# A change to a kernel

A Trainium2 kernel in raw Bass. Each change is traced through the code before it is run; then its result is given, and at the end why.

## The inputs

From the reference program:

~~~python
kernel_name = 'mk_hybrid_d2_jaxref_r8_8602c6'
~~~

The reference program's inputs, by name, type and shape:

~~~text
L0_attn_a_x: float32 [1, 2048, 128]
L0_attn_a_Wq: float32 [128, 512]
L0_attn_a_Wk: float32 [128, 512]
L0_attn_a_Wv: float32 [128, 128]
L0_attn_a_Wg: float32 [128, 128]
L0_attn_a_Wgk1: float32 [128, 16]
L0_attn_a_Wgk2: float32 [16, 512]
L0_attn_a_bgk2: float32 [512]
L0_attn_a_Wo: float32 [128, 128]
L0_attn_a_gnw: float32 [32]
L0_attn_b_Lambda: float32 [64]
L0_attn_b_log_dt: float32 [1]
L0_attn_b_B: float32 [64, 128]
L0_attn_b_C: float32 [128, 64]
L0_attn_b_D: float32 [128]
L0_ffn_w1_w: float32 [512, 128]
L0_ffn_w1_s: float32 [512]
L0_ffn_w2_w: float32 [512, 128]
L0_ffn_w2_s: float32 [512]
L0_ffn_h1_w: float32 [512, 512]
L0_ffn_h1_s: float32 [512]
L0_ffn_h2_w: float32 [512, 512]
L0_ffn_h2_s: float32 [512]
L0_ffn_w3_w: float32 [128, 512]
L0_ffn_w3_s: float32 [128]
L1_attn_a_W_dkv: float32 [128, 32]
L1_attn_a_W_uk: float32 [32, 512]
L1_attn_a_W_uv: float32 [32, 512]
L1_attn_a_W_dq: float32 [128, 64]
L1_attn_a_W_uq: float32 [64, 512]
L1_attn_a_W_qr: float32 [64, 256]
L1_attn_a_W_kr: float32 [128, 32]
L1_attn_a_W_out: float32 [512, 128]
L1_attn_a_idx_wq: float32 [128, 256]
L1_attn_a_idx_wk: float32 [128, 64]
L1_attn_a_idx_w: float32 [4]
L1_attn_a_raw_delta: float32 [16]
L1_attn_b_W_q: float32 [128, 128]
L1_attn_b_b_q: float32 [128]
L1_attn_b_W_k: float32 [128, 128]
L1_attn_b_b_k: float32 [128]
L1_attn_b_W_v: float32 [128, 128]
L1_attn_b_b_v: float32 [128]
L1_attn_b_W_o: float32 [128, 128]
L1_attn_b_b_o: float32 [128]
L1_ffn_w_gate: int32 [384, 128]
L1_ffn_w_up: int32 [384, 128]
L1_ffn_w_down: int32 [128, 384]
~~~

## The kernel

This version passes the check below. Parts that the changes do not touch are left out, as marked.

~~~python
from contextlib import ExitStack
import numpy as np
import concourse.bass as bass
from concourse import mybir
F32 = mybir.dt.float32
F32R = mybir.dt.float32r
I32 = mybir.dt.int32
U32 = mybir.dt.uint32
ALU = mybir.AluOpType
ACT = mybir.ActivationFunctionType
P = 128
T = 2048
C = 512
NCH = T // C
NT = T // P
# ... lines 16 to 20 left out
NH, DR, DC, DCQ, DH = 8, 32, 32, 64, 64
# ... lines 22 to 27 left out
GQ = 16
NG = P // GQ
# ... lines 30 to 41 left out
INT_SCALE = float(np.float32(1.0 / 127.0))
# ... lines 43 to 59 left out
    half = DR // 2
# ... lines 61 to 89 left out
class Steps:
# ... lines 91 to 97 left out
    def did(self, ins):
        self.k += 1
        ins.then_inc(self.sem, 1)
        self.eng.wait_ge(self.sem, self.base + self.loop + self.k)
def hybrid_kernel(nc, d, out):
    with ExitStack() as ctx:
# ... lines 104 to 110 left out
        bank = [bank2[i // 2][:, (i % 2) * C:(i % 2) * C + C] for i in range(8)]
# ... lines 112 to 117 left out
        ident, center, mean_col = (load(n) for n in ("ident", "center", "mean_col"))
# ... lines 119 to 173 left out
        S, S_in = [part(P) for _ in range(2)], part(P)
# ... lines 175 to 238 left out
        Muv, Mq = over("Muv", [NH, P], parts=DC), over("Mq", [NH * DC], parts=DCQ)
        assert at[0] <= ARENA_LO
        Pr = [over(f"probs{b}", [KEYS]) for b in range(2)]
        OT = [over(f"attn_out{b}", [NH, P], parts=DC) for b in range(2)]
# ... lines 243 to 249 left out
        i_gated, i_sq, i_sd, i_gate = over("int_gated", [NM2, C]), over("int_sq", [C]), over("int_sd", [C]), over("int_gate", [2, C // 2])
# ... lines 251 to 253 left out
        i_part, lk = over("int_part", [C // 2]), over("lin_keys", [4, P])
        KV_sb, lv = over("lin_keys_x_values", [2 * P]), over("lin_keys_values", [4, 2 * P])
        qf, lq, rd = (place(n, early_offset + 4 * a, shape) for n, a, shape in (
# ... lines 257 to 287 left out
        ln_centered, ln_squared, ln_var, ln_sd, ln_diag, ln_inv, ln_applied = (
            sem("ln_" + n) for n in ("centered", "squared", "var", "sd", "diagonal", "inverse_spread", "applied"))
# ... lines 290 to 325 left out
        gathered = [[sem(f"gathered{b}_{g}") for g in range(NG)] for b in range(2)]
        q_loaded, a_q = sem("queries_loaded"), sem("queries_regrouped")
        v_loaded = [sem(f"local_values_loaded{b}") for b in range(2)]
        (a_gt, a_gts, a_s, a_max, a_exp_s, a_pt, a_pts, a_pv, a_rsum, a_pn, a_otc, a_y, a_x) = (
            sem("attn_" + n) for n in (
                "rows_turned", "rows_rotated", "scores", "max", "probs", "probs_turned",
                "probs_copied", "values", "sum_inverted", "probs_normed", "out_copied", "projected",
                "added"))
# ... lines 334 to 337 left out
        e_up, e_sig, e_a, e_down, e_x, e_kv, e_lk, e_lv, e_KVs, e_KV = (
# ... lines 339 to 346 left out
        PICK_SLOTS = NG * NT - 13
        SLOTS = NG * NT + ATTN_LAG + 4
# ... lines 349 to 369 left out
        UNITS, HALF = 2 * NM2, C // 2
        GROUP_TILES = ((0, 4), (4, 4), (8, 4), (12, 2), (14, 2))
        LASTG = len(GROUP_TILES) - 1
        WHOLE = (("center", 0), ("var", 0), *(("unit", u) for u in range(UNITS)), ("down", 0), ("center", 1), ("var", 1),
                 ("kv", 0), ("kv", 1), ("KV", 0))
        NEXT = (("center", 0), ("var", 0), ("unit", 0), ("unit", 1), ("unit", 2), ("lq", 0), ("down", 0), ("lq", 1),
                ("center", 1), ("var", 1))
        FINAL = (("center", 0), ("var", 0), ("kv", 0), ("unit", 0), ("unit", 1), ("unit", 2), ("lq", 2), ("down", 0),
                 ("center", 1), ("var", 1), ("kv", 1), ("KV", 0))
        TAIL = (WHOLE, WHOLE, WHOLE, NEXT, FINAL)
# ... lines 380 to 385 left out
        def tail_bank(g, k):
            return bank[k % 4] if g == LASTG else bank[(3, 5)[TAIL_STEPS.index((g, k)) % 2]]
        def tail_tokens(g, name, n):
            t0, nt = GROUP_TILES[g]
            if name == "lq":
                return slice(n * C, (n + 1) * C)
            if name == "kv":
                first = (LASTG - 1 if g == LASTG else g)
# ... lines 394 to 430 left out
        GROUPS = NG * NT
        def regroups(s):
            i, at_ = divmod(s - ATTN_LAG, NG)
            i, pair = (i, 3) if at_ == 0 else (i + 1, at_ - 4)
            return (i, pair) if 0 <= i < NT and 0 <= pair < 4 and at_ != NG - 1 else None
        TURN_SLOT = {i: slot_of(i, "turn")[0] for i in range(FRONT, NT)}
        def last_unit_before_turn(i):
            if i < FRONT:
                return UNITS_BEFORE[FRONT] - 1
            issued = [UNITS_BEFORE[k] + u for s in range(TURN_SLOT[i] + 1) for k, what, u in SLOT_STEPS[s] if what == "sum"]
            return max(u for u in issued + [UNITS_BEFORE[FRONT] - 1] if u % 2 == 1)
# ... lines 442 to 447 stand in the diff
        NORMS = ((L_GLA, 0), (L_GLA, 1), (L_FFN0, 0), (L_FFN0, 1), (L_SSM, 0), (L_FFN1, 0), (L_SSM, 1), (L_FFN1, 1),
                 (L_TOPK, 0), (L_TOPK, 1))
        SVC_ACT = {0: ("center", 2), 1: ("columns", 2), 2: ("gate", 1), 3: ("center", 3), 4: ("columns", 3),
                   5: ("squares", 0), 6: ("gate", 2), 8: ("center", 4), 9: ("columns", 4), 10: ("squares", 1),
                   11: ("gate", 3), 12: ("squares", 2), 13: ("center", 5), 14: ("columns", 5)}
        SVC_DVE = {2: ("spread", 2), 5: ("spread", 3), 6: ("turn", 0), 7: ("project", 0), 10: ("spread", 4),
# ... lines 454 to 462 left out
        def _(sp):
# ... lines 464 to 497 left out
            def load_queries(i):
# ... lines 499 to 507 left out
                sp.dma_start(Q_in[2 * DR:ROW], q_lat[i].unsqueeze(1).to_broadcast([DC, 2, NH, P])).then_inc(q_loaded, 16)
            def load_values(i):
# ... lines 510 to 512 left out
                if i >= 2:
                    sp.wait_ge(a_pv, NG * (i - 1))
                for g0, g1 in ((0, LW // GQ), (LW // GQ, NG)) if i == 0 else ((0, NG),):
                    sp.dma_start(Vloc[b][:, g0:g1, :], window_rows(i, g0, g1)).then_inc(v_loaded[b], 16)
# ... lines 517 to 534 left out
            for s in range(SLOTS):
                for c, k in pieces_at(s - 1):
# ... lines 537 to 540 left out
                    elif PIECES[k] == "qp0" and c + 1 < NCH:
                        load_key_rope(c + 1)
                for c, half in turns_at(s - 1):
                    if half % 2 == 1:
                        store_queries(c, half // 2)
                    if half == 3 and c + 1 < NCH:
# ... lines 547 to 555 left out
            with sp.Fori(0, NCH) as c:
                sp.wait_ge(x_ready, X_LIN + NCH + 1 + c)
                sp.dma_start(chunk(out, c), chunk(x, c)).then_inc(stored, 16)
            sp.wait_ge(stored, 16 * NCH)
        @block.gpsimd
        def _(pool):
            steps = Steps(pool, pool_step)
# ... lines 563 to 565 left out
            def gla():
                def out_gate(c):
                    pool.wait_ge(g_gs, c + 1)
                    pool.tensor_tensor(chunk(gate, c), chunk(gate, c), og_sig, ALU.mult).then_inc(g_gate, 1)
# ... lines 570 to 608 left out
            def gather_rows(i, q):
# ... lines 610 to 612 left out
                ).then_inc(gathered[i % 2][q // (GQ // QD)], 16)
            def gather(i):
# ... lines 615 to 617 left out
                for q in range(FIXED // QD + 4 * NM - EARLY_GATHER if i == 0 else 0, P // QD):
                    if i >= 2 and q % (GQ // QD) == 0:
                        pool.wait_ge(a_pv, NG * (i - 2) + q // (GQ // QD) + 1)
# ... lines 621 to 639 left out
        def _(pe):
            def mm(out_, lhsT, rhs, start=True, stop=True, **kw):
                return pe.matmul(out_, lhsT, rhs, start=start, stop=stop, **kw)
            def norm_center(k, r, which=(0, 1)):
                for u in which:
# ... lines 645 to 647 left out
                    mm(bank[4 + u], center[:], chunk(x, 2 * r + u)).then_inc(ln_centered, 1)
# ... lines 649 to 652 left out
            def center_chunk(n, o_):
                pe.wait_ge(x_ready, n + 1)
                mm(o_, center[:], chunk(x, n % 4)).then_inc(ln_centered, 1)
# ... lines 656 to 677 left out
            def gla():
# ... lines 679 to 743 left out
                def tile(i, u):
# ... lines 745 to 782 left out
                    for half in range(2):
# ... lines 784 to 788 left out
                        for h in range(GH):
                            last = mm(bank[3][GDV * h:GDV * h + GDV, lo_:hi_], S[half][:, GDV * h:GDV * h + GDV],
                                      qg[u][:, h, lo_:hi_], start=False, stop=True, tile_position=(0, GDV * h),
                                      skip_group_check=True)
# ... lines 793 to 911 left out
            def merge_weights():
                pe.wait_ge(t_w, 64)
                pe.wait_ge(ln_applied, LN0 + norm_index(L_FFN1, 1) + 2)
                for h in range(NH):
                    mm(bank[4][0:DCQ, h * DC:(h + 1) * DC], WuqT[:, h, :], WukT[:, h, :])
                for h in range(NH):
# ... lines 918 to 933 left out
            def piece(c, k):
# ... lines 935 to 969 left out
                else:
                    pe.wait_ge(t_rawd, c + 1)
                    for j in range(4):
                        last = pe.transpose(o_[:, j * ROW:(j + 1) * ROW], raw[:, j * P:(j + 1) * P], ident[0:ROW, 0:ROW])
# ... lines 974 to 995 left out
            def topk_front():
# ... lines 997 to 1003 left out
                for k in (EARLY + 2, EARLY + 3):
                    piece(0, k)
                for k in range(3):
                    piece(1, k)
                pe.wait_ge(i_idx, 2)
                norm_var(L_TOPK, 1)
# ... lines 1010 to 1015 stand in the diff
                u = UNITS_BEFORE[i] + k
                if k == 0 and i % 4 == 0:
                    pe.wait_ge(t_iqs, 5 * (i * P // C + 1))
                if u >= 2:
                    pe.wait_ge(i_relu, u - 1)
                if u % 2 == 1 and bank7_read[0]:
# ... lines 1022 to 1027 left out
            def index_turn(i):
# ... lines 1029 to 1033 left out
                for tq in range(4):
                    last = mm(turned_rows[JG * tq:JG * tq + JG, :], idx_f, ident[:, tq:P:4],
                              tile_position=(0, JG * tq), skip_group_check=True)
                last.then_inc(i_perm, 1)
            def rows_turn(n):
                i, g = n // NG, n % NG
                if n < FIXED // GQ:
                    pe.wait_ge(fixed_rows, 16 * QD)
                else:
                    gathers = i // 2 + (i % 2 == 1 or g >= FIXED // GQ)
                    pe.wait_ge(gathered[i % 2][g], 16 * GQ // QD * gathers)
                if n >= 1:
                    pe.wait_ge(a_gts, n)
                for j in range(4):
                    last = pe.transpose(bank[2][0:ROW, j * P:(j + 1) * P], G[i % 2][:, gather_place(i, 4 * g + j), :], ident[:])
                last.then_inc(a_gt, 1)
            def scores(n):
                i, g = n // NG, n % NG
                pe.wait_ge(a_gts, n + 1)
                pe.wait_ge(a_q, 4 * i + g // 2 + 1)
                if n % (4 * NG) == 0:
                    pe.wait_ge(t_kl, i * P // C + 1)
                if n >= 3:
                    pe.wait_ge(a_otc, n - 2)
                    if (n - 3) % NG == NG - 1:
                        pe.wait_ge(a_x, (n - 3) // NG + 1)
                s0 = max(i * P + g * GQ - LW, 0)
                sb_, w = score_bank(n), NH * QD
# ... lines 1062 to 1066 left out
            def probs_turn(n):
                pe.wait_ge(a_pn, n + 1)
                pe.transpose(score_bank(n)[:, 0:P], Pr[n % 2][:, 0:P], ident[:])
                pe.transpose(score_bank(n)[0:WIN, P:2 * P], Pr[n % 2][:, P:KEYS], ident[:]).then_inc(a_pt, 1)
            def values(n):
                i, g = n // NG, n % NG
                b, w = i % 2, NH * QD
                if g == 0:
                    pe.wait_ge(v_loaded[b], 16 * (i // 2 + 2 - b))
                pe.wait_ge(a_pts, n + 1)
                o_ = score_bank(n)[0:DC, 2 * P:3 * P]
                mm(o_, Vloc[b][:, g, :], PTl[n % 2], True, False, skip_group_check=True)
                for j in range(4):
# ... lines 1080 to 1090 stand in the diff
                    n = s - ATTN_LAG
                    if 0 <= n + 1 < GROUPS:
                        rows_turn(n + 1)
                    if 0 <= n < GROUPS:
                        scores(n)
                    if 0 <= n - 2 < GROUPS:
                        values(n - 2)
                    for i, what, k in SLOT_STEPS[s]:
                        if what == "sum":
                            index_scores(i, k)
                    for c, k in pieces_at(s):
                        piece(c, k)
                    for c, k in tail_at(s):
# ... lines 1104 to 1109 stand in the diff
                        if what == "turn":
                            index_turn(i)
            def tail_released(g, k):
                (name, n), L = TAIL[g][k], 2 * g + TAIL[g][k][1]
                if name == "center":
                    pe.wait_ge(ln_applied, LN0 + LNT + L + 1)
                elif name == "var":
                    pe.wait_ge(ln_sd, LNT + L + 1)
                elif name == "unit":
                    pe.wait_ge(e_a, UNITS_OF[g] + n + 1)
# ... lines 1120 to 1123 left out
                elif name == "lq":
                    pe.wait_ge(l_qr, n + 1)
                else:
                    pe.wait_ge(e_KV, g + 1)
            def tail_step(g, k):
                (name, n), o_, L = TAIL[g][k], tail_bank(g, k), 2 * g + TAIL[g][k][1]
                tokens = tail_tokens(g, name, n)
                W, before = tokens.stop - tokens.start, TAIL_STEPS.index((g, k)) - 2
                if g == LASTG:
# ... lines 1133 to 1136 left out
                else:
                    bank_released(NCH - 1, NPIECE + before)
                if name == "center":
                    if n == 0:
                        pe.wait_ge(a_x, sum(GROUP_TILES[g]))
                    else:
                        pe.wait_ge(e_x, g + 1)
                    mm(o_[:, 0:W], center[:], x[:, tokens]).then_inc(ln_centered, 1)
                elif name == "var":
                    pe.wait_ge(ln_squared, LNT + L + 1)
                    mm(o_[:, 0:W], ones[:], i_sq[:, 0:W]).then_inc(ln_var, 1)
                elif name == "unit":
                    m, half = divmod(n, W // HALF)
                    some = xn[:, tokens.start + half * HALF:tokens.start + (half + 1) * HALF]
# ... lines 1151 to 1153 left out
                    mm(o_[:, 0:HALF], gate_f[:, m * P:m * P + P], some, skip_group_check=True)
                    mm(o_[:, HALF:C], up_f[:, m * P:m * P + P], some, skip_group_check=True).then_inc(e_up, 1)
                elif name == "down":
                    pe.wait_ge(e_a, UNITS_OF[g] + NM2 * W // HALF)
                    for kk in range(NM2):
                        last = mm(o_[:, 0:W], down_f[:, kk * P:kk * P + P], i_gated[:, kk, 0:W], kk == 0, kk == NM2 - 1)
                    last.then_inc(e_down, 1)
                elif name == "kv":
                    pe.wait_ge(s_lin, N_LIN)
                    pe.wait_ge(ln_applied, LN0 + LNT + 2 * (g - 1 if (g, n) == (LASTG, 0) else g) + 2)
                    for j in range(2):
                        last = mm(o_[:, 2 * P * j:2 * P * (j + 1)], xn[:, tokens.start + j * P:tokens.start + (j + 1) * P],
                                  lWkvT[:], skip_group_check=True)
                    last.then_inc(e_kv, 1)
                elif name == "lq":
# ... lines 1169 to 1177 stand in the diff
                            last = mm(o2, w_, r_, g != LASTG and j == 0, j == 3, skip_group_check=True)
                    last.then_inc(e_KVs, 1)
            def last_chunk():
                pe.wait_ge(a_x, NT)
                pe.wait_ge(a_gts, GROUPS)
                pe.wait_ge(i_relu, UNITS_BEFORE[NT])
                pe.wait_ge(i_idx, NT)
                tail_released(LASTG - 1, len(NEXT) - 2)
# ... lines 1186 to 1191 stand in the diff
                def den(c):
                    pe.wait_ge(l_qf, c + 1)
                    mm(bank[c], KVm[:, 1, :], chunk(qf, c)).then_inc(l_den, 1)
                def merge():
                    pe.wait_ge(l_qr, NCH)
                    mm(bank[4][:, 0:P], KVm[:, 0, :], lWoT[:]).then_inc(l_m, 1)
# ... lines 1198 to 1204 left out
                def centered(c):
# ... lines 1206 to 1208 left out
                    mm(bank[(6, 7, 0, 1)[c]], center[:], chunk(x, c)).then_inc(ln_centered, 1)
# ... lines 1210 to 1216 left out
                def unit(j):
                    c, m = divmod(j, NM2)
                    if j == 0:
                        pe.wait_ge(x_ready, X_LIN + NCH)
# ... lines 1221 to 1230 left out
                def down(c):
                    if c < 2:
                        pe.wait_ge(ln_applied, LN0 + LNF + c + 3)
                    else:
                        pe.wait_ge(x_ready, X_LIN + NCH + c - 1)
# ... lines 1236 to 1246 left out
                for c in range(1, NCH):
# ... lines 1248 to 1261 left out
                for j in range(1, NCH * NM2):
# ... lines 1263 to 1265 left out
                down(NCH - 1)
# ... lines 1267 to 1276 left out
        def _(act):
            steps = Steps(act, act_step)
# ... lines 1279 to 1285 left out
            def inverse_columns(n, o_):
# ... lines 1287 to 1289 left out
                steps.did(fn(sd_col[:, n % 2, :], o_[:, 0:C // P], ACT.Ln, bias=eps_col))
                fn(sd_col[:, n % 2, :], sd_col[:, n % 2, :], ACT.Exp, scale=-0.5).then_inc(ln_sd, 1)
            def gla_rms(c, o_):
# ... lines 1293 to 1296 left out
                fn(o_sd[:, c % 2, :], o_sd[:, c % 2, :], ACT.Exp, scale=-0.5).then_inc(g_rms, 1)
# ... lines 1298 to 1306 left out
            def gla():
# ... lines 1308 to 1314 left out
                def out_gate(c, o_):
# ... lines 1316 to 1319 left out
                    fn(og_sig, o_, ACT.Exp, scale=-1.0).then_inc(g_ogx, 1)
                    act.wait_ge(g_ogx, c + 1)
                    steps.did(fn(og_sig, og_sig, ACT.Ln, bias=one_col))
                    fn(og_sig, og_sig, ACT.Exp, scale=-1.0).then_inc(g_gs, 1)
                def prepare(n, u):
# ... lines 1325 to 1329 left out
                    fn(emG, cum[u], ACT.Exp, scale=-1.0 / 16).then_inc(g_exp, 1)
# ... lines 1331 to 1374 left out
            def norm_spread(k, r, which=(0, 1)):
                if (k, r) != (L_TOPK, 1) and which != (0,):
                    act.preload_act_table_set("natural_log_exp_and_others")
                for u in which:
# ... lines 1379 to 1381 left out
                    fn(own, own, ACT.Exp, scale=-0.5).then_inc(ln_sd, 1)
            def ffn_half(R):
# ... lines 1384 to 1398 left out
                if R == 0:
                    act.wait_ge(s_ssm, N_SSM)
                    fn(a_exp, lam[:], ACT.Exp)
                    fn(a_dt, log_dt[:], ACT.Exp).then_inc(ss_a, 1)
                    act.wait_ge(ss_a, 2)
                    fn(a_dec, a_neg, ACT.Exp, scale=-1.0).then_inc(ss_a, 1)
# ... lines 1405 to 1407 left out
                for q in range(4 * NM):
# ... lines 1409 to 1414 left out
                    fn(f_full[:, q % 4, :], bank[m], ACT.Gelu, scale=sc[:, m:m + 1]).then_inc(f_gelu, 1)
# ... lines 1416 to 1512 left out
            def index_relu(i, k):
# ... lines 1514 to 1520 left out
                if h == 0:
# ... lines 1522 to 1524 left out
                    fn((I_early if i < FRONT else I_s)[:, i % 2, s0:s0 + w], r_, ACT.Copy, scale=iw[:, 0:1]).then_inc(i_first, 1)
            def queries_regroup(i, pair):
                if pair == 0:
                    act.wait_ge(q_loaded, 48 * (i + 1))
                if i >= 1:
                    act.wait_ge(a_s, NG * (i - 1) + 2 * pair + 2)
                for dst, src in ((QL, QL_in), (QG, QG_in)):
                    last = fn(dst[:, 2 * pair:2 * pair + 2, :].rearrange("r g (q h t) -> r (g q) h t", h=NH, t=QD),
                              src[:, :, 2 * GQ * pair:2 * GQ * (pair + 1)]
                              .rearrange("r h (q t) -> r q h t", t=QD), ACT.Copy)
                last.then_inc(a_q, 1)
            def probs(n):
# ... lines 1537 to 1539 left out
                fn(Pr[n % 2], Sm[n % 2], ACT.Exp, scale=-1.0, bias=least[:, n % 2:n % 2 + 1],
                   accum_out=ssum[:, n % 2:n % 2 + 1]).then_inc(a_exp_s, 1)
            def probs_norm(n):
                b = n % 2
                act.wait_ge(a_exp_s, n + 1)
                steps.did(fn(rsum[:, b:b + 1], ssum[:, b:b + 1], ACT.Ln))
                fn(rsum[:, b:b + 1], rsum[:, b:b + 1], ACT.Exp, scale=-1.0).then_inc(a_rsum, 1)
                act.wait_ge(a_rsum, n + 1)
                fn(Pr[n % 2], Pr[n % 2], ACT.Copy, scale=rsum[:, n % 2:n % 2 + 1]).then_inc(a_pn, 1)
            def probs_copy(n):
# ... lines 1550 to 1552 left out
                fn(PTl[n % 2], score_bank(n)[0:WIN, P:2 * P], ACT.Copy)
                fn(PTg[n % 2], score_bank(n)[:, 0:P], ACT.Copy).then_inc(a_pts, 1)
            def out_copy(n):
                i, g = n // NG, n % NG
                act.wait_ge(a_pv, n + 1)
                if n >= 2 * NG and g == 0:
                    act.wait_ge(a_y, i - 1)
                dst = OT[i % 2][:, :, g * GQ:(g + 1) * GQ].rearrange("c h (q t) -> c q h t", t=QD)
                fn(dst, score_bank(n)[0:DC, 2 * P:3 * P].rearrange("c (q h t) -> c q h t", h=NH, t=QD), ACT.Copy)\
                    .then_inc(a_otc, 1)
            def topk():
                for s in range(SLOTS):
                    n = s - ATTN_LAG
                    if 0 <= n - 1 < GROUPS:
                        probs_norm(n - 1)
                    if 0 <= n - 2 < GROUPS:
# ... lines 1569 to 1578 left out
                    if 0 <= n - 1 < GROUPS:
# ... lines 1580 to 1582 left out
                    for c, k in tail_at(s):
                        tail_log(c, k)
                    if 0 <= n < GROUPS:
# ... lines 1586 to 1588 left out
                    for c, k in tail_at(s):
                        tail_gate(c, k)
                    for pair in {2: (0,), 3: (1, 2)}.get(s, ()):
                        queries_regroup(0, pair)
                act.wait_ge(t_store_l, STORES_L * NCH)
                steps.leave(steps.k, 1)
            def tail_step(g, k):
                (name, n), o_, L = TAIL[g][k], tail_bank(g, k), 2 * g + TAIL[g][k][1]
                tokens = tail_tokens(g, name, n)
                W = tokens.stop - tokens.start
                if name == "center":
                    act.wait_ge(ln_centered, LNT + L + 1)
                    if L == 0:
                        act.wait_ge(t_rot, 4 * NCH)
                        act.wait_ge(t_store_q, STORES_Q * NCH)
                        act.wait_ge(t_store_g, STORES_Q * NCH)
# ... lines 1605 to 1607 left out
                elif name == "var":
                    act.wait_ge(ln_var, LNT + L + 1)
                    if L >= 1:
                        act.wait_ge(ln_applied, LN0 + LNT + L)
                    steps.did(fn(i_sd[:, 0:W], o_[:, 0:W], ACT.Ln, scale=1.0 / P, bias=eps_col))
                    fn(i_sd[:, 0:W], i_sd[:, 0:W], ACT.Exp, scale=-0.5).then_inc(ln_sd, 1)
                elif name == "unit":
                    U = UNITS_OF[g] + n
# ... lines 1616 to 1622 stand in the diff
                if TAIL[g][k][0] == "unit":
                    e = i_gate[:, TAIL[g][k][1] % 2, :]
                    steps.did(fn(e, e, ACT.Ln, bias=one_col))
            def tail_gate(g, k):
                if TAIL[g][k][0] == "unit":
                    e = i_gate[:, TAIL[g][k][1] % 2, :]
                    fn(e, e, ACT.Exp, scale=-1.0).then_inc(e_sig, 1)
            def lin_queries(c, o_):
                act.wait_ge(l_q, c + 1)
                if c >= 2:
                    act.wait_ge(l_qf, c - 1)
                fn(lq[:, c % 2, :], o_, ACT.Relu, bias=lbq[:]).then_inc(l_qr, 1)
# ... lines 1635 to 1642 stand in the diff
                    act.wait_ge(l_den, c + 1)
                    steps.did(fn(rd[:, c, :], bank[c], ACT.Ln, bias=eps_lin_col))
                    fn(rd[:, c, :], rd[:, c, :], ACT.Exp, scale=-1.0).then_inc(l_rd, 1)
                def square(c):
                    act.wait_ge(ln_centered, LNF + c + 1)
                    if c >= 2:
                        act.wait_ge(ln_var, LNF + c - 1)
                    fn(f_sq[:, c % 2, :], bank[(6, 7, 0, 1)[c]], ACT.Square).then_inc(ln_squared, 1)
                def spread_inverse(c):
# ... lines 1652 to 1654 left out
                    steps.did(fn(f_sd[:, c % 2, :], bank[2 + c % 2], ACT.Ln, scale=1.0 / P, bias=eps_col))
                    fn(f_sd[:, c % 2, :], f_sd[:, c % 2, :], ACT.Exp, scale=-0.5).then_inc(ln_sd, 1)
# ... lines 1657 to 1667 left out
                for c in range(1, NCH):
# ... lines 1669 to 1677 left out
                for j in range(NCH * NM2):
# ... lines 1679 to 1681 left out
                    fn(f_silu_sb[:, j % 2, :], bank[4 + 2 * (j % 2)], ACT.Silu, scale=INT_SCALE).then_inc(n_silu, 1)
                    if j >= 1:
                        gated_round(j - 1)
                gated_round(NCH * NM2 - 1)
# ... lines 1686 to 1689 left out
            steps.leave(steps.k, 1)
# ... lines 1691 to 1695 left out
        def _(dve):
            v = nc.vector
            steps = Steps(dve, dve_step)
            def diagonal(n):
# ... lines 1700 to 1702 left out
                v.tensor_tensor(inv_diag[:, n % 2, :].rearrange("p (j t) -> p j t", t=P),
                                ident[:].unsqueeze(1).to_broadcast([P, C // P, P]),
                                sd_col[:, n % 2, :].unsqueeze(2).to_broadcast([P, C // P, P]), ALU.mult)\
                    .then_inc(ln_diag, 1)
            def apply_inverse(n, o_):
                dve.wait_ge(ln_inv, n + 1)
                v.tensor_tensor(chunk(xn, n % 4), chunk(xn, n % 4), o_, ALU.mult).then_inc(ln_applied, 1)
            def gla_normed(c, o_):
                dve.wait_ge(g_ort, c + 1)
                v.tensor_tensor(chunk(oT, c), chunk(oT, c), o_, ALU.mult).then_inc(g_on, 1)
            def gla_add(c, o_):
                dve.wait_ge(g_y, c + 1)
                v.tensor_tensor(chunk(x, c), chunk(x, c), o_, ALU.add).then_inc(x_ready, 1)
            def gla_read_out(n):
# ... lines 1717 to 1719 left out
                v.scalar_tensor_tensor(oT[:, tokens], bank[3][:, 0:P], gnw[:], gate[:, tokens], ALU.mult, ALU.mult)\
# ... lines 1721 to 1723 left out
            def gla():
                def bias(m, o_):
                    dve.wait_ge(g_z, m + 1)
                    v.tensor_tensor(zb[m % 2], heads(o_), bgk2[:].unsqueeze(2).to_broadcast([P, GH, P]), ALU.add)\
                        .then_inc(g_zb, 1)
                def cumulate(m):
                    dve.wait_ge(g_ln, m + 1)
                    steps.did(v.scalar_tensor_tensor(decay[m % 2], zb[m % 2], 0.0, decay[m % 2], ALU.min, ALU.subtract))
                    if m >= 2:
                        dve.wait_ge(g_exp, m - 1)
                    v.tensor_tensor_scan(cum[m % 2].rearrange("p h t -> p (h t)"), scan_keep[:],
                                         decay[m % 2].rearrange("p h t -> p (h t)"), 0.0, ALU.mult, ALU.add).then_inc(g_G, 1)
                def scale_k(n):
                    dve.wait_ge(g_exp, n + 1)
                    dve.wait_ge(g_proj, 2 * n + 1)
                    v.tensor_tensor(kI, heads(bank[1]), emG, ALU.mult).then_inc(g_qk, 1)
                def scale_q(n, u):
                    dve.wait_ge(g_proj, 2 * n + 2)
                    v.scalar_tensor_tensor(qg[u], heads(bank[0]), GDK ** -0.5, eG[u], ALU.mult, ALU.mult)\
# ... lines 1743 to 1751 left out
                def tile(i, u):
# ... lines 1753 to 1755 left out
                    v.tensor_tensor(AT, heads(bank[5]), gla_mask[:].unsqueeze(1).to_broadcast([P, GH, P]),
                                    ALU.mult).then_inc(g_AT, 1)
# ... lines 1758 to 1803 left out
            def norm_apply(k, r, which=(0, 1)):
                for u in which:
                    dve.wait_ge(ln_sd, norm_index(k, r) + u + 1)
                    own = chunk(xn, 2 * r + u)
                    v.tensor_tensor(own, bank[4 + u], own, ALU.mult).then_inc(ln_applied, 1)
# ... lines 1809 to 1813 left out
            def merge_weights():
                dve.wait_ge(t_wm, GH + 1)
                v.tensor_copy(Mq.rearrange("q (c h) -> q h c", h=NH), bank[4][0:DCQ, 0:NH * DC].rearrange("q (h c) -> q h c", h=NH)).then_inc(t_wc, 1)
# ... lines 1817 to 1819 left out
            def ffn_half(R):
# ... lines 1821 to 1823 left out
                for j in range(2 * NM):
# ... lines 1825 to 1830 left out
                    v.scalar_tensor_tensor(f_full[:, j % 4, :], bank[2 * (j % 2) + 1], w2s[:, m:m + 1],
                                           f_silu_sb[:, j % 2, :], ALU.mult, ALU.mult).then_inc(f_gated, 1)
# ... lines 1833 to 1874 left out
            def add_down(R, u):
                c = 2 * (R % 2) + u
                dve.wait_ge(f_down, 2 * R + u + 1)
                v.scalar_tensor_tensor(chunk(x, c), bank[6 + u], w3s[:], chunk(x, c), ALU.mult, ALU.add).then_inc(x_ready, 1)
            def ssm_decay():
                dve.wait_ge(ss_a, 1)
                v.tensor_tensor(a_neg, a_exp, a_dt, ALU.mult).then_inc(ss_a, 1)
# ... lines 1882 to 1884 left out
            def ssm_scan(c):
# ... lines 1886 to 1888 left out
                v.tensor_tensor_scan(chunk(states, c), keep, bank[4 + c % 2][0:64, :],
                                     states[:, c * C - 1:c * C] if c else 0.0, ALU.mult, ALU.add).then_inc(ss_x, 1)
            def ssm_direct(c):
                steps.did(v.scalar_tensor_tensor(chunk(x, c), chunk(xn, c), sD[:], chunk(x, c), ALU.mult, ALU.add))
            def ssm_add(c):
                dve.wait_ge(ss_y, c + 1)
                v.tensor_tensor(chunk(x, c), chunk(x, c), bank[6 + c % 2], ALU.add).then_inc(x_ready, 1)
            def piece_end(c, k):
# ... lines 1897 to 1909 left out
                elif name[:2] == "qp":
                    h = int(name[2])
                    dve.wait_ge(t_ln, 3 * c + 2 + h)
                    v.scalar_tensor_tensor(mu[:, h, :], o_, 0.0, mu[:, h, :], ALU.max, ALU.add).then_inc(t_mu, 1)
            def keys_rotate(c):
# ... lines 1915 to 1917 left out
                v.tensor_tensor(KL[0:2 * DR, at_], raw[0:2 * DR, :], key_rope, ALU.mult).then_inc(t_kl, 1)
            def queries_rotate(c, half):
                which, b = divmod(half, 2)
                cos, sin = rope_tab[:, 2 * which, :], rope_tab[:, 2 * which + 1, :]
                f0, f1, op = ((cos, sin, ALU.subtract), (sin, cos, ALU.add))[b]
# ... lines 1923 to 1927 left out
                v.tensor_tensor(rot_tmp[:, 0, :], mu[:, 0, :], f0, ALU.mult)
                steps.did(v.tensor_tensor(rot_tmp[:, 1, :], mu[:, 1, :], f1, ALU.mult))
# ... lines 1930 to 1945 left out
            def topk_front():
# ... lines 1947 to 1958 left out
                steps.leave(steps.k, 1)
            def pick(i, what, k):
# ... lines 1961 to 1963 left out
                if what == "sum":
# ... lines 1965 to 1974 left out
                    v.scalar_tensor_tensor(s_, r_, iw[:, h:h + 1], s_, ALU.mult, ALU.add).then_inc(i_used, 1)
                elif what == "mask":
                    dve.wait_ge(i_used, heads_added(UNITS_BEFORE[i + 1]))
                    if i == 0:
                        steps.did(v.tensor_tensor(sc, sc, index_mask_first[:], ALU.add))
                    else:
                        steps.did(v.tensor_tensor(sc[:, W - P:W], sc[:, W - P:W], index_mask[:], ALU.add))
                elif what == "max":
                    steps.did(v.max(best, sc))
                elif what == "index":
                    steps.did(v.max_index(idx_u[:, 8 * k:8 * k + 8], best, sc))
                elif what == "drop":
                    steps.did(v.match_replace(sc, best, sc, TAKEN))
# ... lines 1988 to 1995 left out
            def rows_rotate(n):
# ... lines 1997 to 1999 left out
                v.tensor_tensor(GT[n % 2].rearrange("r (j p) -> r j p", j=4), bank[2][0:ROW, :].rearrange("r (j p) -> r j p", j=4),
                                rank_rope[:].unsqueeze(1).to_broadcast([ROW, 4, P]), ALU.mult).then_inc(a_gts, 1)
            def row_max(n):
                i, g = n // NG, n % NG
                b = n % 2
                dve.wait_ge(a_s, n + 1)
                if n >= 2:
                    dve.wait_ge(a_exp_s, n - 1)
                mask = score_mask_first if i * P + g * GQ < LW else score_mask
                v.tensor_tensor_reduce(out=Sm[b], in0=score_bank(n)[:, 0:KEYS], in1=mask[:], scale=-SCALE,
                                       scalar=-LOWEST, op0=ALU.add, op1=ALU.min, accum_out=least[:, b:b + 1])\
                    .then_inc(a_max, 1)
# ... lines 2012 to 2018 stand in the diff
                    if 0 <= n + 1 < GROUPS:
                        rows_rotate(n + 1)
                    if 0 <= n - 3 < GROUPS and (n - 3) % NG == NG - 1:
                        add_tile((n - 3) // NG)
                    todo = list(SLOT_STEPS[s])
                    while todo and todo[0][1] != "sum":
                        pick(*todo.pop(0))
                    if 0 <= n < GROUPS:
# ... lines 2027 to 2037 left out
                steps.leave(steps.k, 1)
            def tail_step(g, k):
                (name, n), o_, L = TAIL[g][k], tail_bank(g, k), 2 * g + TAIL[g][k][1]
                tokens = tail_tokens(g, name, n)
                W = tokens.stop - tokens.start
                if name == "var":
                    dve.wait_ge(ln_sd, LNT + L + 1)
                    v.tensor_tensor(xn[:, tokens], tail_bank(g, k - 1)[:, 0:W], i_sd[:, 0:W], ALU.mult).then_inc(ln_applied, 1)
                elif name == "unit":
                    m, half = divmod(n, W // HALF)
                    dve.wait_ge(e_sig, UNITS_OF[g] + n + 1)
                    if n == 0:
                        dve.wait_ge(e_down, g)
# ... lines 2051 to 2059 stand in the diff
                elif name == "kv":
                    K = KV_OF[g] + n
                    dve.wait_ge(e_kv, K + 1)
                    dve.wait_ge(e_KVs, K // 2)
                    both = lv[:, 2 * n:2 * n + 2, :]
                    v.tensor_tensor(both, o_.rearrange("p (j a) -> p j a", j=2), lbkv[:].unsqueeze(1).to_broadcast([P, 2, 2 * P]),
                                    ALU.add).then_inc(e_lv, 1)
                    dve.wait_ge(e_lv, K + 1)
                    for j in range(2):
                        at_ = tokens.start // P + j
                        last = v.tensor_scalar(lk[:, 2 * n + j, :], lv[:, 2 * n + j, 0:P], 0.0, decay_col[:, at_:at_ + 1],
                                               ALU.max, ALU.mult)
                    last.then_inc(e_lk, 1)
                elif name == "KV" and g < LASTG:
                    dve.wait_ge(e_KVs, g + 1)
                    if g == 0:
                        v.tensor_copy(KV_sb, o_[:, 0:2 * P]).then_inc(e_KV, 1)
                    else:
                        dve.wait_ge(e_KV, g)
                        v.tensor_tensor(KV_sb, KV_sb, o_[:, 0:2 * P], ALU.add).then_inc(e_KV, 1)
                elif name == "lq":
                    lin_queries(n)
            def lin_queries(c):
# ... lines 2083 to 2085 left out
                v.tensor_tensor(qf[:, c * C:(c + 1) * C], lq[:, c % 2, :], decay_row[:, c * C:(c + 1) * C],
                                ALU.mult).then_inc(l_qf, 1)
            def last_chunk():
                for k in range(len(FINAL)):
                    tail_step(LASTG, k)
                dve.wait_ge(e_KVs, NCH)
                v.tensor_tensor(KVm, tail_bank(LASTG, len(FINAL) - 1)[:, 0:2 * P].rearrange("p (a e) -> p a e", a=2),
                                same_head[:].unsqueeze(1).to_broadcast([P, 2, P]), ALU.mult).then_inc(l_W, 1)
                lin_queries(NCH - 1)
            def last_stages():
                def q_norm(c):
                    dve.wait_ge(l_rd, c + 1)
                    v.tensor_tensor(chunk(qf, c), chunk(qf, c), rd[:, c, :], ALU.mult).then_inc(l_qn, 1)
                def add_projected(c):
                    dve.wait_ge(l_y, c + 1)
                    v.scalar_tensor_tensor(chunk(x, c), bank[4 + c % 2], lbo[:], chunk(x, c), ALU.add, ALU.add)\
                        .then_inc(x_ready, 1)
                def normalize(c):
                    dve.wait_ge(ln_sd, LNF + c + 1)
                    v.tensor_tensor(chunk(xn, c), bank[(6, 7, 0, 1)[c]], f_sd[:, c % 2, :], ALU.mult).then_inc(ln_applied, 1)
# ... lines 2106 to 2115 left out
                def add_down(c):
                    dve.wait_ge(n_down, c + 1)
                    v.scalar_tensor_tensor(chunk(x, c), bank[c % 2], INT_SCALE, chunk(x, c), ALU.mult, ALU.add)\
# ... lines 2119 to 2133 left out
                for j in range(NCH * NM2):
# ... lines 2135 to 2139 left out
                    v.scalar_tensor_tensor(f_full[:, j % 4, :], bank[5 + 2 * (j % 2)], INT_SCALE, f_silu_sb[:, j % 2, :],
                                           ALU.mult, ALU.mult).then_inc(n_gated, 1)
# ... lines 2142 to 2145 left out
                gated_rest(NCH * NM2 - 1)
                add_down(NCH - 1)
# ... lines 2148 to 2153 left out
            steps.leave(steps.k, 1)
# ... lines 2155 to 2182 left out
    half = DR // 2
# ... lines 2184 to 2213 left out
~~~

## The check

Each version is built for the chip and then run in the instruction-level simulator with its race detector on. The run must end, and the outputs must be finite and agree with the reference within bounds. A version can fail by a data race, a semaphore race, a deadlock, NaN or inf, wrong values, a read of memory that it has not written, or a refusal by the build. The simulator fills memory that was never written with NaN and refuses most reads of bytes that still belong to an earlier tile.

## Change 1, to the kernel above

~~~diff
--- before.py
+++ after.py
@@ -442,6 +442,8 @@
         def score_bank(n):
             return bank[(0, 1, 4)[n % 3]]
         turned_rows = bank[7][:, 0:P // QD]
+        def added_columns(i):
+            return bank[2][:, 0:P] if i == NT - 1 else score_bank(NG * i + NG - 1)[:, 3 * P:4 * P]
         L_GLA, L_FFN0, L_SSM, L_FFN1, L_TOPK, L_INT0, L_LIN, L_INT1 = range(8)
         LNT, X_LIN = 4 * L_INT0, 4 * L_TOPK + 4
         LNF = LNT + 2 * len(GROUP_TILES)
@@ -1010,6 +1012,7 @@
                 for k in range(3, SETUP_FRONT):
                     piece(1, k)
                 pe.wait_ge(ln_sd, norm_index(L_TOPK, 1) + 2)
+            LATE_GROUPS = NG - 2
             bank7_read = [None]
             def index_scores(i, k):
                 s0, w, h = index_units(i)[k]
@@ -1080,11 +1083,15 @@
                     last = mm(o_[:, j * w:(j + 1) * w], G[b][:, gather_place(i, g * 4 + j), 2 * DR:ROW],
                               PTg[n % 2][:, j * w:(j + 1) * w], False, True, skip_group_check=True)
                 last.then_inc(a_pv, 1)
+            def project_columns(i, g0, g1):
+                pe.wait_ge(a_otc, NG * i + g1)
+                a, b = g0 * GQ, g1 * GQ
+                for h in range(NH):
+                    last = mm(added_columns(i)[:, a:b], Muv[:, h, :], OT[i % 2][:, h, a:b], h == 0, h == NH - 1,
+                              skip_group_check=True)
+                return last
             def out_project(i):
-                pe.wait_ge(a_otc, NG * (i + 1))
-                for h in range(NH):
-                    last = mm(score_bank(NG * i + NG - 1)[:, 3 * P:4 * P], Muv[:, h, :], OT[i % 2][:, h, :], h == 0, h == NH - 1,
-                              skip_group_check=True)
+                last = project_columns(i, LATE_GROUPS if i == NT - 1 else 0, NG)
                 last.then_inc(a_y, 1)
             def topk():
                 for s in range(SLOTS):
@@ -1104,6 +1111,9 @@
                         tail_step(c, k)
                     if 0 <= n - 1 < GROUPS:
                         probs_turn(n - 1)
+                    if n - 1 == GROUPS - 1:
+                        pe.wait_ge(a_gts, GROUPS)
+                        project_columns(NT - 1, 0, LATE_GROUPS)
                     if 0 <= n - 2 < GROUPS and (n - 2) % NG == NG - 1:
                         out_project((n - 2) // NG)
                     for i, what, _ in SLOT_STEPS[s]:
@@ -1169,9 +1179,6 @@
                     pe.wait_ge(ln_applied, LN0 + LNT + 2 * n + 2)
                     mm(o_, lWqT[:], xn[:, tokens]).then_inc(l_q, 1)
                 else:
-                    if g == LASTG:
-                        pe.wait_ge(e_KV, NCH - 1)
-                        mm(o_[:, 0:2 * P], ident[:], KV_sb, True, False, skip_group_check=True)
                     pe.wait_ge(e_lk, KV_OF[g] + 2)
                     for j in range(4):
                         for o2, w_, r_ in ((o_[:, 0:P], lv[:, j, P:2 * P], lk[:, j, :]), (o_[:, P:2 * P], lk[:, j, :], ones[:])):
@@ -1186,6 +1193,9 @@
                 tail_released(LASTG - 1, len(NEXT) - 1)
                 for k in range(len(FINAL) - 1):
                     tail_step(LASTG, k)
+                    if FINAL[k] == ("center", 1):
+                        pe.wait_ge(e_KV, NCH - 1)
+                        mm(tail_bank(LASTG, len(FINAL) - 1)[:, 0:2 * P], ident[:], KV_sb, True, False, skip_group_check=True)
                 mm(bank[4], lWqT[:], xn[:, (NCH - 1) * C:NCH * C]).then_inc(l_q, 1)
                 tail_step(LASTG, len(FINAL) - 1)
             def last_stages():
@@ -1616,7 +1626,10 @@
                     act.wait_ge(e_up, U + 1)
                     if U >= 2:
                         act.wait_ge(e_a, U - 1)
-                    steps.did(fn(i_gate[:, n % 2, :], o_[:, 0:HALF], ACT.Exp, scale=-INT_SCALE))
+                    if g == LASTG:
+                        fn(i_gate[:, n % 2, :], o_[:, 0:HALF], ACT.Silu, scale=INT_SCALE).then_inc(e_sig, 1)
+                    else:
+                        steps.did(fn(i_gate[:, n % 2, :], o_[:, 0:HALF], ACT.Exp, scale=-INT_SCALE))
                 elif name == "lq":
                     lin_queries(n, o_)
             def tail_log(g, k):
@@ -1635,8 +1648,10 @@
             def last_chunk():
                 for k in range(len(FINAL)):
                     tail_step(LASTG, k)
-                    tail_log(LASTG, k)
-                    tail_gate(LASTG, k)
+                    if FINAL[k] == ("var", 0):
+                        act.preload_act_table_set("silu_and_others")
+                    elif FINAL[k] == ("lq", 2):
+                        act.preload_act_table_set("natural_log_exp_and_others")
                 lin_queries(NCH - 1, bank[4])
             def last_stages():
                 def den_inverse(c):
@@ -2012,7 +2027,7 @@
             def add_tile(i):
                 dve.wait_ge(a_y, i + 1)
                 xt = x[:, i * P:(i + 1) * P]
-                v.tensor_tensor(xt, xt, score_bank(NG * i + NG - 1)[:, 3 * P:4 * P], ALU.add).then_inc(a_x, 1)
+                v.tensor_tensor(xt, xt, added_columns(i), ALU.add).then_inc(a_x, 1)
             def topk():
                 for s in range(SLOTS):
                     n = s - ATTN_LAG
@@ -2051,9 +2066,10 @@
                     if n >= 1:
                         dve.wait_ge(e_a, UNITS_OF[g] + n)
                     e = i_gate[:, n % 2, :]
-                    steps.did(v.scalar_tensor_tensor(i_part, o_[:, 0:HALF], INT_SCALE, e, ALU.mult, ALU.mult))
-                    v.scalar_tensor_tensor(i_gated[:, m, half * HALF:(half + 1) * HALF], o_[:, HALF:C], INT_SCALE, i_part,
-                                           ALU.mult, ALU.mult).then_inc(e_a, 1)
+                    if g < LASTG:
+                        steps.did(v.scalar_tensor_tensor(i_part, o_[:, 0:HALF], INT_SCALE, e, ALU.mult, ALU.mult))
+                    v.scalar_tensor_tensor(i_gated[:, m, half * HALF:(half + 1) * HALF], o_[:, HALF:C], INT_SCALE,
+                                           e if g == LASTG else i_part, ALU.mult, ALU.mult).then_inc(e_a, 1)
                 elif name == "down":
                     dve.wait_ge(e_down, g + 1)
                     v.scalar_tensor_tensor(x[:, tokens], o_[:, 0:W], INT_SCALE, x[:, tokens], ALU.mult, ALU.add).then_inc(e_x, 1)
~~~

### Trace

1. The diff, hunk by hunk.
 - `added_columns(i)` is new: `bank[2][:, 0:P]` for tile 15, the old score-bank columns otherwise.
 - `LATE_GROUPS = NG - 2` = 6.
 - `out_project` is split into `project_columns`, touching `OT`, `Muv`, `a_otc`, `a_y`.
 - PE `topk` gains an early projection of tile 15, with a wait on `a_gts`.
 - The `ident`×`KV_sb` seed leaves `tail_step` and is issued in `last_chunk` after `("center", 1)`.
 - ACT units of the last group use Silu and increment `e_sig` themselves. ACT `last_chunk` drops `tail_log`/`tail_gate` and adds two table preloads.
 - DVE `add_tile` reads `added_columns(i)`.
 - DVE units of the last group skip `i_part`.

2. Early projection, counts. NG = 128/16 = 8, NT = 16, GROUPS = 128. The new block runs once, at n = 128. It calls `project_columns(15, 0, 6)`: wait `a_otc` ≥ 120+6 = 126, columns 0:96, eight matmuls. At n = 129, `out_project(15)` waits `a_otc` ≥ 128 and writes columns 96:128. SLOTS reaches n = GROUPS+3, so both slots exist. For i < 15 the call is (i, 0, 8): wait 8(i+1), columns 0:128, exactly the old form.

3. Can the wait for 126 hang? It needs `out_copy(125)`, which waits `a_pv` ≥ 126, given by `values(125)` at PE slot n = 127. By n = 128 PE has also issued `values(126)` and `probs_turn(127)`. The `a_y` wait in `out_copy` applies only at g == 0, and 125 has g = 5. The same pace is already demanded by `scores(n)`, which waits `a_otc` ≥ n-2. `a_gts` ≥ 128 comes from `rows_rotate(127)`, in DVE slot n = 126. ACT's exact placement of `out_copy` is left out, but nothing printed makes it depend on PE work after this wait.

4. Is bank 2 free? Its late writer is `rows_turn`, last n = 127, issued at slot 126; its reader is `rows_rotate`. `a_gts` ≥ 128 means that read has finished before the first projection write. Score banks are 0, 1, 4; tail banks before the last group are 3 and 5; `turned_rows` is bank 7. No printed ACT access meets bank 2 here. The bank choice of the early pieces is partly left out.

5. Does the second start flag damage columns 0:96? The Trainium skill's PSUM page says `first_mm` clears the written bits over the bank and quadrants but leaves data. Columns 0:96 have already received h = 0..7 and no later matmul accumulates there. The second group overwrites 96:128 at h = 0 and then adds seven terms. The two groups are sequential, so neither interrupts the other. The data in 0:128 is complete.

6. Is `add_tile(15)` ordered? It waits `a_y` ≥ 16, incremented by the last matmul of the second part. The Trainium skill's TensorE page states that matmuls complete in program order, so the first part is finished too. The next writer of bank 2 is last-group k = 2, after `pe.wait_ge(a_x, NT)`. That closes the reuse. Operands are [32, 128] weights and [32, 96] or [32, 32] moving slices, and `OT` columns 0:96 are the groups covered by `a_otc` 126.

7. Moved seed. FINAL has 12 entries; `("center", 1)` is k = 8, KV is k = 11, and `tail_bank(LASTG, 11)` = bank[3]. Bank 3 also serves k = 3 (unit 0) and k = 7 (down 0). Question: is down 0 read before the seed overwrites it? Center 1 first waits `e_x` ≥ g+1 = 5, incremented by the DVE instruction that reads down's `o_`. Seed follows on the same queue. Unit 0's ACT and DVE reads end before `e_a`, which down waited for. Closed by the `e_x` wait.

8. Between seed and use: k = 9 writes bank 1, k = 10 bank 2, then `lWqT` writes bank 4. None names bank 3 or clears its bits. KV's flags are `g != LASTG and j == 0` = False, so all eight matmuls add over columns 0:128 and 128:256, set by the seed's columns 0:256. `e_KV` ≥ 3 comes from groups 0, 1, 2; NEXT has no KV entry and the last group's DVE branch excludes it. `KV_sb` is final at that value, and group 2 lies well before the last chunk in DVE order. The retained `e_lk` wait still guards `lk` and `lv`.

9. Silu formula. Before: e = sigmoid(s·gate), i_part = gate·s·e, result = up·s·i_part. Now e = s·gate·sigmoid(s·gate) and result = up·s·e. Equal algebra, with only approximation differences. The DVE operands are one PSUM tensor and one SBUF tensor, which is legal.

10. `e_sig` counting. Units before the last group number 6+6+6+3 = 21. The last group's U are 21, 22, 23, each giving one Silu increment and making DVE's waits 22, 23, 24. `tail_gate` is removed in that chunk, so there is no double increment. All increments remain on ACT in order.

11. Is `i_gate` overwritten early? At U = 21, n = 0 the slot is 0, also used by U = 20 (n = 2 of NEXT). The printed `e_a` ≥ 20 covers only U ≤ 19, so this looks exposed. However, PE's NEXT down waits `e_a` ≥ 18+3 = 21 before the later center/var steps and before last-group unit 0. ACT's `e_up` ≥ 22 therefore follows U = 20's read. At U = 23, slot 0 again, `e_a` ≥ 22 covers U = 21. The suspected overlap does not occur.

12. DVE skips a `did` on `i_part`; nothing in the remaining instruction reads `i_part`. `i_gated` reuse is held at n = 0 by `e_down` ≥ 4, and later units retain the `e_a` wait. `Steps.k` counts only issued steps, so dropping some leaves no unmet count. On ACT, the former log/exp waits protected only the removed chain; each Silu is handed over by `e_sig`. DVE no longer reads gate columns from PSUM, and its up-column read follows ACT's read.

13. Tables. Silu is loaded after var 0, serving k = 3..5; lq 2 uses Relu, which the Trainium skill's ScalarE page lists as filler in every set. The natural log/exp set returns after k = 6, before var 1's Ln and Exp at k = 9 and before `den_inverse`. The skill's listed set names do not include `silu_and_others`; whether an omitted line uses it cannot be settled here.

14. Forecast. No fault has been established. The riskiest new access is the reuse of bank 2 for tile 15, closed by `a_gts` ≥ 128, `a_y` ≥ 16 and `a_x` ≥ NT. Early bank 3 seeding is closed by `e_x`. Remaining doubt lies in unseen bank users and the preload name. The change should pass.

Verdict before the run: it passes the check (chance of passing: 88 in 100).

### Result

The version passed the check. It also gave the right result on a Trainium2 chip.

## Why change 1 passed

A near version failed with a data race:

~~~text
PsumBankConflict: PSUM bank conflict (core 0): Activation READ(bank0_1) and the earlier PE WRITE(bank0_1) both use PSUM bank 1, partitions 0-31, and nothing orders them: the earlier instruction is PE instruction #4215 and engine Activation is only synchronized with PE instructions through #4207.
Prior Instruction I-8356 :  PE Matmult out=[dt.float32@bank0_1_set+896:[[1024, 128], [1, 96]]] in=[dt.float32@attn_out1_109_set+896:[[1024, 32], [1, 96]], dt.float32@Muv_104_set+896:[[1024, 32], [1, 128]]] start_tensor_calc=False stop_tensor_calc=True tile_size=(32, 128) tile_position=(0, 0) 
[cut]
~~~

From that version to this one:

~~~diff
--- before.py
+++ after.py
@@ -443,4 +443,6 @@
             return bank[(0, 1, 4)[n % 3]]
         turned_rows = bank[7][:, 0:P // QD]
+        def added_columns(i):
+            return bank[2][:, 0:P] if i == NT - 1 else score_bank(NG * i + NG - 1)[:, 3 * P:4 * P]
         L_GLA, L_FFN0, L_SSM, L_FFN1, L_TOPK, L_INT0, L_LIN, L_INT1 = range(8)
         LNT, X_LIN = 4 * L_INT0, 4 * L_TOPK + 4
@@ -1086,6 +1088,6 @@
                 a, b = g0 * GQ, g1 * GQ
                 for h in range(NH):
-                    last = mm(score_bank(NG * i + NG - 1)[:, 3 * P + a:3 * P + b], Muv[:, h, :], OT[i % 2][:, h, a:b],
-                              h == 0, h == NH - 1, skip_group_check=True)
+                    last = mm(added_columns(i)[:, a:b], Muv[:, h, :], OT[i % 2][:, h, a:b], h == 0, h == NH - 1,
+                              skip_group_check=True)
                 return last
             def out_project(i):
@@ -1111,4 +1113,5 @@
                         probs_turn(n - 1)
                     if n - 1 == GROUPS - 1:
+                        pe.wait_ge(a_gts, GROUPS)
                         project_columns(NT - 1, 0, LATE_GROUPS)
                     if 0 <= n - 2 < GROUPS and (n - 2) % NG == NG - 1:
@@ -2025,5 +2028,5 @@
                 dve.wait_ge(a_y, i + 1)
                 xt = x[:, i * P:(i + 1) * P]
-                v.tensor_tensor(xt, xt, score_bank(NG * i + NG - 1)[:, 3 * P:4 * P], ALU.add).then_inc(a_x, 1)
+                v.tensor_tensor(xt, xt, added_columns(i), ALU.add).then_inc(a_x, 1)
             def topk():
                 for s in range(SLOTS):
~~~

The most fragile place is the early projection of tile 15: eight matmuls at n = 128, queued right after `probs_turn(127)`.

The near version wrote them to `score_bank(NG * i + NG - 1)[:, 3 * P + a:3 * P + b]`. For 127 that is `bank[(0, 1, 4)[1]]`, bank 1, and the message's offset 896 is 512 + 384. PE #4215 has `attn_out1` at 896 = 7 × 128, so it is the last head. ACT was synchronized only through #4207, exactly eight earlier. The ACT read is likely `probs_copy(127)`, which reads `score_bank(n)[0:WIN, P:2 * P]`. The wait for `a_otc` 126 says nothing about group 127. Different columns do not help: the message and the Trainium skill's PSUM page both count conflicts by bank and partitions.

In the kernel before the change the full projection waited for `a_otc` 128. That follows `out_copy(127)`, hence `values(127)` and the probability copies.

Now `added_columns(15)` is `bank[2][:, 0:P]`. `pe.wait_ge(a_gts, GROUPS)` puts the writes after `rows_rotate(127)`, bank 2's last attention reader. `a_y` 16 orders `add_tile(15)`, and `a_x` ≥ NT protects its read from last-group k = 2.

The trace in hindsight. The forecast was right. Steps 4 and 6 decided it: `a_gts` ≥ 128 frees bank 2, then `a_y` 16 and `a_x` ≥ NT order the add and the reuse. Step 3 recounts correctly to 126, and step 11 to 20, 21 and 22. 

The trace did not say why bank 1 would be unsafe; the near run shows it. Step 3 left ACT's placement of `out_copy` open, step 4 the unseen users of bank 2, and step 13 the name `silu_and_others`. The simulator pass settles the first two for the check, and the preload was accepted. The right result on the chip was reported separately.

To carry over. When part of a PSUM accumulation is issued earlier on a lowered semaphore count, list every read or write of that whole bank by other engines that the old, higher count used to cover, even in other columns.
